# A change to a kernel

A Trainium2 kernel in raw Bass. Each change is traced through the code before it is run; then its result is given, and at the end why.

## The inputs

The reference program's inputs, by name, type and shape:

~~~text
x: float32 [256, 512]
src: int32 [4352]
dst: int32 [4352]
edge_weight: float32 [4352]
L0_gnn_W: float32 [512, 512]
L0_gnn_b: float32 [512]
L0_mix_W_qkv: float32 [512, 1536]
L0_mix_random_matrix: float32 [64, 32]
L0_mix_W_out: float32 [512, 512]
L0_mix_b_out: float32 [512]
L0_ffn_Wg: float32 [512, 8]
L0_ffn_bg: float32 [8]
L0_ffn_W1: float32 [8, 512, 64]
L0_ffn_b1: float32 [8, 64]
L0_ffn_W2: float32 [8, 64, 512]
L0_ffn_b2: float32 [8, 512]
L1_gnn_weight: float32 [512, 512]
L1_gnn_bias: float32 [512]
L1_mix_w_qkv: float32 [1536, 512]
L1_mix_b_qkv: float32 [1536]
L1_mix_w_proj: float32 [512, 512]
L1_mix_b_proj: float32 [512]
L1_mix_w_feat: float32 [256, 512]
L1_ffn_ln1_g: float32 [512]
L1_ffn_ln1_b: float32 [512]
L1_ffn_Wr: float32 [512, 64]
L1_ffn_codebook: float32 [64, 64]
L1_ffn_W1: float32 [64, 512, 64]
L1_ffn_b1: float32 [64, 64]
L1_ffn_W2: float32 [64, 64, 512]
L1_ffn_b2: float32 [64, 512]
L1_ffn_Ws1: float32 [512, 1024]
L1_ffn_bs1: float32 [1024]
L1_ffn_Ws2: float32 [1024, 512]
L1_ffn_bs2: float32 [512]
L1_ffn_ffln_g: float32 [512]
L1_ffn_ffln_b: float32 [512]
L1_ffn_Wf1: float32 [512, 64]
L1_ffn_bf1: float32 [64]
L1_ffn_Wf2: float32 [64, 512]
L1_ffn_bf2: float32 [512]
~~~

## The kernel

This version passes the check below. Parts that the changes do not touch are left out, as marked.

~~~python
from contextlib import ExitStack
import numpy as np
import concourse.bass as bass
from concourse import mybir
ALU = mybir.AluOpType
ACT = mybir.ActivationFunctionType
F32 = mybir.dt.float32
F32R = mybir.dt.float32r
F16 = mybir.dt.float16
I32 = mybir.dt.int32
U32 = mybir.dt.uint32
P = 128
T = 256
D = 512
# ... lines 15 to 17 left out
ET = EDGES // P
HEADS = 8
HD = D // HEADS
FD = HD // 2
E0 = 8
E1 = 64
DFF = 64
M1 = 256
SHARED_GROUPS = 2
GROUPS = SHARED_GROUPS + E1 * DFF // D
UNITS = P * DFF // D
# ... lines 29 to 34 left out
VW = D // 2 + 2
# ... lines 36 to 45 left out
V0, GNN0, OUT0, UP0, DOWN0, GNN1, K1, Q1, V1, PROJ1, FFN1 = range(11)
# ... lines 47 to 71 left out
SM_R, SM_WG = 0, HD
SMALL = HD + KT * E0
ST_FEAT, ST_RF = 0, KT * M1
ST_F = ST_RF + KT * E1
# ... lines 76 to 82 stand in the diff
SECOND = (("k1", 2), ("q1", 2))
PAIR = (("k1", 1), ("q1", 1))
ELU = (("q", 1), ("k", 1))
LN = (("ln0", 2), ("ln1", 2), ("ln2", 2), ("ln3", 2), ("ln5", 2))
# ... lines 87 to 108 left out
    before = 0
# ... lines 110 to 114 left out
def nth(name, n):
    return series(name)[1] + n
# ... lines 117 to 122 left out
def gnn_kernel(nc, x, edges, stream, cols, small, bg, rows0, rows1, codebook, b2_0, b2_1, wf2, out):
    with ExitStack() as ctx:
        def sb(name, shape, dt=F32):
            return ctx.enter_context(nc.sbuf_tensor(name, shape, dt))
        sems = {}
        def sem(name):
            name = series(name)[0]
            if name not in sems:
                sems[name] = ctx.enter_context(nc.semaphore(name))
            return sems[name]
        bank = [ctx.enter_context(nc.psum_tensor(f"bank{i}", [P, 512], F32)) for i in range(8)]
# ... lines 134 to 139 left out
        base = sb("base", [P, NT, D])
        xn = sb("xn", [P, NT, D])
        xT_hi = sb("xT_hi", [P, 1024], F32R)
        xT_lo = sb("xT_lo", [P, 1024], F32R)
        v_hi = sb("v_hi", [P, NT * 2 * VW], F32R)
        v_lo = sb("v_lo", [P, NT * 2 * VW], F32R)
        pr_hi = sb("proj_hi", [P, 1024], F32R)
# ... lines 147 to 152 stand in the diff
        kf_lo = sb("kf_lo", [P, 512], F32R)
        fa = sb("fa", [P, 1024])
        fb = sb("fb", [P, 1024])
        adj_hi = sb("adj_hi", [P, 2, 512], F32R)
        adj_lo = sb("adj_lo", [P, 2, 512], F32R)
        sel = sb("sel", [P, (GROUPS - SHARED_GROUPS) * P], F16)
# ... lines 159 to 165 stand in the diff
        bgs = sb("bgs", [P, E0])
        ident = sb("ident", [P, P])
        iota = sb("iota", [P, T])
        blockmask = sb("blockmask", [P, 256])
        edge_i = sb("edge_i", [P, 3, ET], I32)
        edge_f = sb("edge_f", [P, 2, ET])
        ew_hi = sb("ew_hi", [P, ET], F32R)
# ... lines 173 to 179 stand in the diff
        mv = sb("mv", [P, NT, 2])
        ve = sb("ve", [P, NT])
# ... lines 182 to 186 left out
        lg = sb("logits", [P, NT, E1])
        pe_ = sb("expl", [P, NT, E0])
        top = sb("top", [P, NT, 8])
        topi = sb("topi", [P, NT, 8], U32)
        topf = sb("topf", [P, NT, 8])
# ... lines 192 to 199 stand in the diff
        deg = sb("deg", [P, NT])
        degr = sb("degr", [P, NT])
# ... lines 202 to 218 left out
        def values(t, tt, at=0, to=D // 2):
# ... lines 220 to 224 left out
        ewf = edge_i[:, 2, :].bitcast(F32)
        @block.sync
        def _(sp):
            sp.dma_start(edge_i[:, 2, :], edges[:, 2, :]).then_inc(sem("ew_in"), 16)
            sp.dma_start(smr[:, :], small).then_inc(sem("small_in"), 16)
            def load_piece(n, m):
                a = slice(m * D, (m + 1) * D)
                sp.dma_start(raw[:, n, a], stream[n, :, a]).then_inc(sem(f"piece{n}{m}_in"), 16)
            load_piece(0, 0)
            load_piece(0, 1)
            for tt in range(NT):
                sp.dma_start(xs[:, tt, :], x[tt * P:(tt + 1) * P, :]).then_inc(sem(f"x{tt}_in"), 16)
            load_piece(0, 2)
            load_piece(0, 3)
            def load(r, lap=None):
                if r >= RAWS + UNSPLIT:
                    sp.wait_ge(sem("raw_used"), at(r - RAWS - UNSPLIT + 1, lap, BODY))
                elif r >= RAWS:
                    sp.wait_ge(sem("fold_done"), nth("fold_done", 2 * (r - RAWS) + 2))
                sp.dma_start(raw[:, r % RAWS, :], stream[at(r, lap, BODY)]).then_inc(sem(f"raw_in{r % RAWS}"), 16)
            for m in range(KT):
# ... lines 246 to 255 stand in the diff
            for r in range(3, steady):
                load(r)
                if r == 10:
                    sp.wait_ge(sem("o_done"), nth("o_done", 2))
                    sp.dma_start(rows[:, ROW_V1, :], rows1[ROW_V1, :].partition_broadcast(P))\
                      .then_inc(sem("v1_row_in"), 16)
# ... lines 262 to 267 stand in the diff
            with sp.Fori(0, LAPS) as lap:
                for k in range(BODY):
                    load(steady + k, lap)
            sp.wait_ge(sem("y_done"), 2)
            sp.dma_start(out[0:P, :], xs[:, 0, :]).then_inc(sem("stored"), 16)
            for h in range(2):
                a = slice(h * 256, (h + 1) * 256)
                sp.wait_ge(sem("y_done"), 3 + h)
                sp.dma_start(out[P:2 * P, a], xs[:, 1, a]).then_inc(sem("stored"), 16)
            sp.wait_ge(sem("stored"), 16 * 3)
        @block.gpsimd
        def _(pool):
            pool.memset(mhalf[:, :], -0.5).then_inc(sem("mhalf_made"), 1)
            pool.memset(ident[:, :], 0.0).then_inc(sem("zeroed"), 1)
            pool.iota(iota[:, :], [[1, T]], 0, 0, allow_small_or_imprecise_dtypes=True).then_inc(sem("iota_made"), 1)
            pool.wait_ge(sem("zeroed"), 1)
            pool.affine_select(out=ident[:, :], in_=ident[:, :], compare_op=ALU.not_equal, fill=1.0, base=0,
                               pattern=[[-1, P]], channel_multiplier=1).then_inc(sem("ident_made"), 1)
            def rsqrt(tag):
                pool.wait_ge(sem("mhalf_made"), 1)
                for tt in range(NT):
                    pool.wait_ge(sem(f"{tag}_var"), nth(f"{tag}_var", tt + 1))
# ... lines 290 to 302 stand in the diff
                for n, row in enumerate((ROW_GNN1, ROW_PROJ1)):
                    for tt in range(NT):
                        if n == 0:
                            pool.wait_ge(sem("x2"), tt + 1)
                        else:
                            pool.wait_ge(sem("base1"), tt + 1)
                        pool.tensor_tensor(base[:, tt, :], (base if n else xs)[:, tt, :], rows[:, row, :],
                                           ALU.add).then_inc(sem("base1"), 1)
            pool.wait_ge(sem("fold_done"), nth("fold_done", 4))
            pool.iota(iota2[:, :], [[0, 2], [1, E1]], 0, 0,
                      allow_small_or_imprecise_dtypes=True).then_inc(sem("iota2_made"), 1)
# ... lines 314 to 326 left out
        def weights_ready(eng, i, lap=None):
            eng.wait_ge(sem("raw_used"), at(raw_index(i) - UNSPLIT + 1, lap, BODY))
        @block.tensor
        def _(pe):
            def mm3(o, a_hi, a_lo, b_hi, b_lo, first, last):
                pe.matmul(o, a_hi, b_hi, start=first, stop=False)
                pe.matmul(o, a_hi, b_lo, start=False, stop=False)
                return pe.matmul(o, a_lo, b_hi, start=False, stop=last)
            def early(o, parts, late, first=True):
                for k, (a_hi, a_lo, b_hi, b_lo) in enumerate(parts):
                    pe.matmul(o, a_hi, b_hi, start=(first and k == 0), stop=False)
                    if late == "a":
                        pe.matmul(o, a_hi, b_lo, start=False, stop=False)
                    else:
                        pe.matmul(o, a_lo, b_hi, start=False, stop=False)
            def after_low(o, parts, late, event, n):
                pe.wait_ge(sem(event), nth(event, n))
                for k, (a_hi, a_lo, b_hi, b_lo) in enumerate(parts):
                    x, y = (a_lo, b_hi) if late == "a" else (a_hi, b_lo)
                    ins = pe.matmul(o, x, y, start=False, stop=(k == len(parts) - 1))
                return ins
# ... lines 348 to 350 left out
            def token_parts(t_hi, t_lo, i, tt):
                return [(t_hi[:, kt * T + tt * P:kt * T + (tt + 1) * P], t_lo[:, kt * T + tt * P:kt * T + (tt + 1) * P],
                         w_hi[i % SLOTS][:, kt * D:(kt + 1) * D], w_lo[i % SLOTS][:, kt * D:(kt + 1) * D])
                        for kt in range(KT)]
# ... lines 355 to 357 left out
            def turn(tag, tt, halved=False):
                pe.wait_ge(sem(f"{tag}_xn"), nth(f"{tag}_xn", tt + 1))
                for kt in range(KT):
                    b = bank[(4 if halved and kt >= KT // 2 else 6) + tt]
                    ins = pe.transpose(b[:, kt * P:(kt + 1) * P], xn[:, tt, kt * P:(kt + 1) * P], ident[:, :])
                ins.then_inc(sem(f"{tag}_turned"), 1)
# ... lines 364 to 412 left out
                    ins.then_inc(sem("k_done"), 1)
            def key_values(m):
                pe.wait_ge(sem("k_lo"), nth("k_lo", 1))
                pe.wait_ge(sem("v_lo"), nth("v_lo", 2))
# ... lines 417 to 460 left out
            for tt in range(NT):
                for h in range(2):
                    a = slice(tt * P, (tt + 1) * P)
                    pe.matmul(bank[3][:, 384 + 2 * tt:386 + 2 * tt], adj_hi[:, h, a], ones[:, 0:2], start=(h == 0), stop=False)
                    ins = pe.matmul(bank[3][:, 384 + 2 * tt:386 + 2 * tt], adj_lo[:, h, a], ones[:, 0:2], start=False,
# ... lines 466 to 468 left out
            aggregate("agg0_done", 0, 0)
# ... lines 470 to 482 stand in the diff
                    .then_inc(sem("o_done"), 1)
            def spread(tag, g, n, lap=None):
                if g:
                    pe.wait_ge(sem(f"{tag}_act_lo"), at(nth(f"{tag}_act_lo", 2 * g - 2), lap, BODY))
                units = sel[:, n * P:(n + 1) * P] if lap is None else sel[:, bass.ds(lap * (2 * P) + n * P, P)]
# ... lines 488 to 529 left out
            def last_down(tag, i, g):
                weights_ready(pe, i)
                pe.wait_ge(sem("b2_1_lo"), nth("b2_1_lo", 1))
                pe.wait_ge(sem("shares1_lo"), nth("shares1_lo", 1))
# ... lines 534 to 540 stand in the diff
                        if tt == 1 and m == KT // 2:
                            turn_sums(0)
# ... lines 543 to 549 left out
            def logits0(tt):
                pe.wait_ge(sem("ln1_full"), tt + 1)
                for kt in range(KT):
                    a = slice(kt * T + tt * P, kt * T + (tt + 1) * P)
                    b = slice(SM_WG + kt * E0, SM_WG + (kt + 1) * E0)
                    ins = pe.matmul(bank[(4, 1)[tt]][:, 8:16], fb[:, a], smr[:, b], start=(kt == 0),
# ... lines 556 to 562 stand in the diff
            weights_ready(pe, UP0)
            units = [token_parts(xT_hi, xT_lo, UP0, tt) for tt in range(NT)]
            pe.wait_ge(sem("ln1_hi"), nth("ln1_hi", 1))
            early(bank[2][:, :], units[0], "a", False)
            turn("ln1", 1)
# ... lines 568 to 577 stand in the diff
            turn_shares(0)
            turn("h0", 0)
            after_low(bank[3][:, :], units[1], "a", "ln1_lo", 2).then_inc(sem("ffn0_up"), 1)
            turn_shares(1)
            def expert_bias(tt):
# ... lines 583 to 589 stand in the diff
                      for m in range(KT)] for tt in range(NT)]
            expert_bias(0)
            pe.wait_ge(sem("h0_hi"), nth("h0_hi", 1))
            early(bank[0][:, :], units[0], "a", False)
            turn("h0", 1)
            after_low(bank[0][:, :], units[0], "a", "h0_lo", 1).then_inc(sem("ffn0_out"), 1)
# ... lines 596 to 608 stand in the diff
                a = slice(ST_F + kt * 64, ST_F + (kt + 1) * 64)
# ... lines 610 to 617 stand in the diff
            def turned_out(tag, banks, i):
                weights_ready(pe, i)
# ... lines 620 to 701 left out
            units = [token_parts(xT_hi, xT_lo, FFN1, tt) for tt in range(NT)]
# ... lines 703 to 791 left out
        def _(act):
# ... lines 793 to 795 left out
            def high_block(i, lap=None):
# ... lines 797 to 801 left out
                act.activation(w_hi[i % SLOTS][:, :], raw[:, r % RAWS, :], ACT.Copy).then_inc(sem("hi_cut"), 1)
            def high_static():
                r = RAW_STATIC
                act.wait_ge(sem(f"raw_in{r % RAWS}"), nth(f"raw_in{r % RAWS}", 16 * (r // RAWS + 1)))
                act.activation(st_hi[:, :], raw[:, r % RAWS, 0:STATIC], ACT.Copy).then_inc(sem("static_hi_cut"), 1)
            def high(tag, o, i, wait, n, scale=1.0):
                act.wait_ge(sem(wait), nth(wait, n))
                act.activation(o, i, ACT.Copy, scale=scale).then_inc(sem(f"{tag}_hi"), 1)
# ... lines 810 to 817 left out
            def copy_units(tt):
                act.wait_ge(sem("units0"), tt + 1)
                act.activation(xn[:, tt, :], bank[2 + tt][:, :], ACT.Copy)\
                   .then_inc(sem("units0_full"), 1)
            def high_fold(n, h):
                high("fold", folded(wide_hi, n, h), bank[2 + 2 * n + h][:, :].rearrange("p (m c) -> p m c", m=2),
                     "fold_done", 2 * n + h + 1)
# ... lines 825 to 836 stand in the diff
                    high_turned("ln0", xT_hi, j - 8)
# ... lines 838 to 848 left out
                if j == 23:
                    high("k", kf_hi[:, :], xn[:, 1, :], "k_f", 1)
                if j in (25, 29):
# ... lines 852 to 858 stand in the diff
                high("adj", adj_hi[:, h, :], bank[h][:, :], "hot_used", ET)
            high("kv", wide_hi[:, 0:2 * ZW], fb[:, 0:2 * ZW], "ksums", 2)
            high("pr_b", pr_hi[:, D:2 * D], bank[7][:, :], "g_b_done", 1)
# ... lines 862 to 866 left out
            for tt in range(NT):
                act.wait_ge(sem("ln1_turned"), nth("ln1_turned", tt + 1))
                act.activation(tile_of(fb, tt), tile_of_bank(6 + tt), ACT.Copy).then_inc(sem("ln1_full"), 1)
# ... lines 870 to 876 stand in the diff
                act.activation(pe_[:, tt, 0:E0], lg[:, tt, 0:E0], ACT.Exp, bias=wk[:, tt, 0:1],
                               accum_out=wk[:, tt, 1:2]).then_inc(sem("sum0"), 1)
            def hidden(tag, func, g, col, lap=None):
                for j in range(2):
# ... lines 881 to 883 left out
                    for mm in range(2):
                        c = col + 4 * g + 2 * j + mm
                        bias = colsb[:, c:c + 1] if lap is None else colsb[:, bass.ds(lap * 8 + c, 1)]
                        act.activation(fa[:, j * 512 + mm * T:j * 512 + (mm + 1) * T],
# ... lines 888 to 894 stand in the diff
            for tt in range(NT):
                high_turned("ln2", xT_hi, tt)
            high_block(8)
            for tt in range(NT):
                high("sup", pr_hi[:, tt * D:(tt + 1) * D], bank[tt][:, :], "s_done", tt + 1)
# ... lines 900 to 943 left out
            act.activation(rT[:, :], bank[4][0:64, 0:T], ACT.Copy).then_inc(sem("rT"), 1)
# ... lines 945 to 949 left out
            for tt in range(NT):
                act.wait_ge(sem("negmax1"), nth("negmax1", tt + 1))
                act.activation(wk[:, tt, 2:4], top[:, tt, 0:2], ACT.Exp, bias=wk[:, tt, 0:1],
                               accum_out=wk[:, tt, 1:2]).then_inc(sem("sum1"), 1)
# ... lines 954 to 966 left out
            for n in range(STEADY + (LAPS - 1) * BODY, len(FFN1_ORDER)):
                ffn1_step(n, None, FFN1 + n + SLOTS < BLOCKS)
# ... lines 969 to 975 stand in the diff
            def copy_turned(tt, h):
                act.wait_ge(sem("sums_turned"), tt + 1)
                act.activation(fa[:, 2 * h * T:2 * (h + 1) * T].rearrange("p (k t) -> p k t", k=2)[:, :, tt * P:(tt + 1) * P],
                               bank[(6, 4)[h] + tt][:, 2 * h * P:2 * (h + 1) * P].rearrange("p (k t) -> p k t", k=2),
                               ACT.Copy).then_inc(sem("sums_act"), 1)
# ... lines 981 to 999 left out
        def _(dve):
            def stats(tag, tile, tt, event, n):
# ... lines 1002 to 1006 left out
                if tag == "ln3":
                    dve.tensor_scalar(ve2[:, tt:tt + 1], mv[:, tt, 1:2], 1.0 + LN_EPS, LN_EPS * LN_EPS, ALU.mult,
                                      ALU.add).then_inc(sem("normed_var"), 1)
                dve.tensor_scalar(ve[:, tt:tt + 1], mv[:, tt, 1:2], LN_EPS, None, ALU.add)\
                   .then_inc(sem(f"{tag}_var"), 1)
            def normalize(tag, tile, tt, out):
                dve.wait_ge(sem(f"{tag}_rstd"), nth(f"{tag}_rstd", tt + 1))
                dve.tensor_scalar(out, tile, mv[:, tt, 0:1], rstd[:, tt:tt + 1], ALU.subtract,
                                  ALU.mult).then_inc(sem(f"{tag}_xn"), 1)
            def low(tag, o, i, hi, n=1):
                dve.wait_ge(sem(f"{tag}_hi"), nth(f"{tag}_hi", n))
                dve.tensor_tensor(o, i, f32(hi), ALU.subtract).then_inc(sem(f"{tag}_lo"), 1)
# ... lines 1019 to 1036 left out
            xn_tiles = [xn[:, tt, :] for tt in range(NT)]
            fa_tiles = [fa[:, tt * D:(tt + 1) * D] for tt in range(NT)]
# ... lines 1039 to 1044 stand in the diff
                                  0.0, None, ALU.mult).then_inc(sem("value_ones"), 1)
            for q in range(4):
                dve.memset(pcol[32 * q:32 * q + 32, 1:2], float(q))
            dve.memset(pcol[0:64, 3:4], 1.0)
            dve.memset(pcol[64:P, 3:4], 1.0 / LO_SCALE).then_inc(sem("pcol_made"), 1)
# ... lines 1050 to 1053 left out
            def hot_source(j):
                if j >= HOTS:
                    dve.wait_ge(sem("hot_used"), j - HOTS + 1)
                dve.tensor_scalar(hots[j % HOTS][:, T:2 * T], iota[:, :], edge_f[:, 0, j:j + 1], None,
                                  ALU.is_equal).then_inc(sem("hot_src"), 1)
            def hot_target(j):
                return dve.tensor_scalar(hots[j % HOTS][:, 0:T], iota[:, :], edge_f[:, 1, j:j + 1], None, ALU.is_equal)
            def hot_rest(j):
                return dve.tensor_scalar(hots[j % HOTS][:, 3 * T:4 * T], iota[:, :], edge_f[:, 0, j:j + 1],
                                         ew_lo[:, j:j + 1], ALU.is_equal, ALU.mult)
            hot_source(0)
# ... lines 1065 to 1071 stand in the diff
            def low_fold(n, h):
                low("fold", folded(wide_lo, n, h), bank[2 + 2 * n + h][:, :].rearrange("p (m c) -> p m c", m=2),
                    folded(wide_hi, n, h), 2 * n + h + 1)
            for j in range(ET):
# ... lines 1076 to 1084 left out
                    normalize("ln0", x_tiles[j - 6], j - 6, xn_tiles[j - 6])
                if j in (10, 11):
# ... lines 1087 to 1105 stand in the diff
                    dve.wait_ge(sem("q_done"), nth("q_done", 1))
                    dve.tensor_scalar(fa[:, 0:512], bank[2][:, :], 0.0, None, ALU.min).then_inc(sem("q_min"), 1)
                if j == 21:
                    dve.wait_ge(sem("q_exp"), 1)
                    dve.scalar_tensor_tensor(out=fb[:, 0:512], in0=bank[2][:, :], scalar=0.0, in1=fa[:, 512:1024],
                                             op0=ALU.max, op1=ALU.add).then_inc(sem("q_f"), 1)
                if j == 22:
                    dve.wait_ge(sem("k_done"), nth("k_done", 1))
                    dve.tensor_scalar(fb[:, 512:1024], bank[3][:, :], 0.0, None, ALU.min).then_inc(sem("k_min"), 1)
                    low("q", qf_lo[:, :], fb[:, 0:512], qf_hi[:, :])
                if j == 23:
                    dve.wait_ge(sem("k_exp"), nth("k_exp", 1))
                    dve.scalar_tensor_tensor(out=xn[:, 1, :], in0=bank[3][:, :], scalar=0.0, in1=xn[:, 0, :],
                                             op0=ALU.max, op1=ALU.add).then_inc(sem("k_f"), 1)
# ... lines 1120 to 1128 left out
            dve.wait_ge(sem("blockmask"), 1)
            dve.wait_ge(sem("q_lo"), nth("q_lo", 1))
            for m in range(2):
                dve.tensor_tensor(fb[:, m * ZW:m * ZW + 256], bank[2 + m][:, 0:256], blockmask[:, :],
                                  ALU.mult).then_inc(sem("kv_f"), 1)
                dve.tensor_tensor(fb[:, m * ZW + 256:(m + 1) * ZW], blockmask[:, 0:256:HD],
                                  bank[2 + m][:, 256:257].to_broadcast([P, 4]), ALU.mult).then_inc(sem("ksums"), 1)
# ... lines 1136 to 1143 stand in the diff
                if tt == 1:
                    dve.wait_ge(sem("deg_done"), 1)
                for m in range(2):
                    dve.tensor_scalar(nrm[:, tt, 4 * m:4 * m + 4], z_banks[tt][m][:, 256:ZW], NORM_EPS, None,
                                      ALU.add).then_inc(sem("nrm"), 1)
# ... lines 1149 to 1164 left out
            for tt in range(NT):
                dve.wait_ge(sem("agg0_done"), nth("agg0_done", tt + 1))
                dve.scalar_tensor_tensor(out=base[:, tt, :], in0=bank[tt][:, :], scalar=degr[:, tt:tt + 1],
                                         in1=xs[:, tt, :], op0=ALU.mult, op1=ALU.add).then_inc(sem("mixed0"), 1)
# ... lines 1169 to 1172 left out
            for tt in range(NT):
                dve.wait_ge(sem("o_done"), nth("o_done", tt + 1))
                dve.wait_ge(sem("mixed0"), tt + 1)
                dve.tensor_tensor(xs[:, tt, :], bank[2 + tt][:, :], base[:, tt, :], ALU.add).then_inc(sem("x1"), 1)
# ... lines 1177 to 1180 left out
            def select(n, tt, k):
# ... lines 1182 to 1184 left out
                dve.tensor_scalar(wk[:, tt, 0:1], top[:, tt, 0:1], -1.0, None, ALU.mult).then_inc(sem(f"negmax{n}"), 1)
                dve.max_index(topi[:, tt, :], top[:, tt, :], lg[:, tt, 0:w]).then_inc(sem(f"topi{n}"), 1)
                dve.wait_ge(sem(f"topi{n}"), nth(f"topi{n}", tt + 1))
                dve.tensor_copy(topf[:, tt, 0:k], topi[:, tt, 0:k]).then_inc(sem(f"topf{n}"), 1)
            def spread_halves(n, b):
                dve.wait_ge(sem(f"comb{n}_turned"), nth(f"comb{n}_turned", 1))
                dve.tensor_scalar(combT16[64:P, :], b[64:P, 0:T], LO_SCALE, None, ALU.mult)\
                   .then_inc(sem(f"comb{n}_hi"), 1)
                dve.tensor_copy(combT16[0:64, :], b[0:64, 0:T])
                dve.wait_ge(sem(f"comb{n}_hi"), nth(f"comb{n}_hi", 1))
                dve.scalar_tensor_tensor(out=combT16[64:P, :], in0=b[64:P, 0:T], scalar=LO_SCALE,
                                         in1=combT16[64:P, :], op0=ALU.mult, op1=ALU.subtract)\
                   .then_inc(sem(f"comb{n}_16"), 1)
            dve.wait_ge(sem("bg_in"), 16)
            dve.wait_ge(sem("iota2_made"), 1)
            def gate_pick(tt):
                dve.wait_ge(sem("lg0_done"), nth("lg0_done", tt + 1))
                dve.tensor_tensor(lg[:, tt, 0:E0], bank[(4, 1)[tt]][:, 8:16], bgs[:, :],
                                  ALU.add).then_inc(sem("lg0"), 1)
                dve.wait_ge(sem("lg0"), tt + 1)
                select(0, tt, 1)
            def gate_weight(tt):
                dve.wait_ge(sem("sum0"), tt + 1)
# ... lines 1208 to 1215 stand in the diff
                dve.wait_ge(sem("ln1_turned"), nth("ln1_turned", tt + 1))
                dve.scalar_tensor_tensor(out=xn[:, tt, :].rearrange("p (e c) -> p e c", e=E0),
                                         in0=bank[2 + tt][:, :].rearrange("p (e c) -> p e c", e=E0), scalar=0.0,
# ... lines 1219 to 1225 stand in the diff
            gated_units(0)
            gate_pick(1)
# ... lines 1228 to 1234 stand in the diff
            low_shares0(1)
            def hidden(tag, g, routed, lap=None):
                for j in range(2):
# ... lines 1238 to 1260 left out
                    dve.tensor_copy(wide_hi[:, o], fb[:, a]).then_inc(sem(f"{tag}_act_hi"), 1)
# ... lines 1262 to 1265 left out
            for tt in range(NT):
                dve.wait_ge(sem("ffn0_out"), tt + 1)
                dve.tensor_tensor(xs[:, tt, :], bank[tt][:, :], xs[:, tt, :], ALU.add).then_inc(sem("x2"), 1)
                stats("ln2", x_tiles[tt], tt, "x2", tt + 1)
# ... lines 1270 to 1273 left out
                normalize("ln2", x_tiles[tt], tt, xn_tiles[tt])
# ... lines 1275 to 1279 left out
            dve.tensor_tensor(wf1s[:, :, :],
                              raw[:, RAW_STATIC % RAWS, ST_F:ST_F + KT * 64].rearrange("p (k c) -> p k c", k=KT),
                              colsb[:, COL_FF_G:COL_FF_G + KT].unsqueeze(2).to_broadcast([P, KT, 64]),
                              ALU.mult).then_inc(sem("static_scaled"), 1)
            dve.tensor_tensor(colsb[0:64, COL_BF1:COL_BF1 + 1], colsb[0:64, COL_BF1:COL_BF1 + 1], bank[4][0:64, 0:1],
                              ALU.add).then_inc(sem("f1_bias"), 1)
            low_block(7)
            low_static()
            for tt in range(NT):
                low("sup", pr_lo[:, tt * D:(tt + 1) * D], bank[tt][:, :], pr_hi[:, tt * D:(tt + 1) * D], tt + 1)
            dve.wait_ge(sem("cols_in"), 16)
            def negative_norms(n, name):
# ... lines 1292 to 1302 stand in the diff
                    low(name, wide_lo[:, o], f[:, a], wide_hi[:, o], h + 1)
                dve.wait_ge(sem(f"{name}_sq"), nth(f"{name}_sq", 2))
                dve.tensor_tensor(sq[:, 0:512], sq[:, 0:512], sq[:, 512:1024], ALU.add).then_inc(sem(f"{name}_sum"), 1)
                dve.wait_ge(sem(f"{name}_sum"), nth(f"{name}_sum", 1))
                dve.tensor_tensor(sq[:, 0:T], sq[:, 0:T], sq[:, T:2 * T], ALU.add).then_inc(sem(f"{name}_sum"), 1)
# ... lines 1308 to 1334 left out
            def mixed1(tt):
                dve.wait_ge(sem("agg1_done"), nth("agg1_done", tt + 1))
                dve.wait_ge(sem("base1"), 4)
                dve.tensor_tensor(base[:, tt, :], bank[tt][:, :], base[:, tt, :], ALU.add).then_inc(sem("mixed1"), 1)
# ... lines 1339 to 1384 left out
            for tt in range(NT):
                dve.wait_ge(sem("ln3_rstd"), nth("ln3_rstd", tt + 1))
                dve.tensor_scalar(gain[:, tt:tt + 1], rstd[:, tt:tt + 1], 1.0, None, ALU.add)
                dve.tensor_scalar(shift[:, tt:tt + 1], mv[:, tt, 0:1], rstd[:, tt:tt + 1], -1.0, ALU.mult,
                                  ALU.mult).then_inc(sem("shift"), 1)
# ... lines 1390 to 1396 left out
            dve.tensor_scalar(lg[:, :, :], bank[5][:, 0:NT * E1].rearrange("p (t e) -> p t e", t=NT), 1.0 / TEMP,
                              None, ALU.mult).then_inc(sem("lg1"), 1)
# ... lines 1399 to 1409 left out
            for tt in range(NT):
                dve.wait_ge(sem("sum1"), nth("sum1", tt + 1))
                dve.reciprocal(wk[:, tt, 4:5], wk[:, tt, 1:2]).then_inc(sem("score1"), 1)
# ... lines 1413 to 1417 left out
                for k, c in enumerate((comb, comb2)):
                    dve.tensor_scalar(c[:, tt, :], iota2[:, :], topf[:, tt, k:k + 1], wk[:, tt, 5 + k:6 + k],
                                      ALU.is_equal, ALU.mult).then_inc(sem("picked"), 1)
                dve.wait_ge(sem("picked"), 2 * tt + 2)
                dve.tensor_tensor(comb[:, tt, :], comb[:, tt, :], comb2[:, tt, :], ALU.add).then_inc(sem("comb1"), 1)
# ... lines 1423 to 1430 left out
            for n in range(STEADY + (LAPS - 1) * BODY, len(FFN1_ORDER)):
# ... lines 1432 to 1438 stand in the diff
            def copy_turned(tt):
# ... lines 1440 to 1443 left out
            def scaled(tt):
                dve.wait_ge(sem("scales_copied"), tt + 1)
                dve.wait_ge(sem("f1_done"), tt + 1)
                dve.tensor_tensor(rows[0:64, 0, tt * P:(tt + 1) * P], bank[2 + tt][0:64, 0:P],
                                  rows[0:64, 1, tt * P:(tt + 1) * P], ALU.mult).then_inc(sem("f1_scaled"), 1)
            def residual(tt):
                dve.wait_ge(sem("base2"), 2)
                dve.tensor_tensor(base[:, tt, :], base[:, tt, :], xn[:, tt, :], ALU.add).then_inc(sem("base3"), 1)
# ... lines 1452 to 1458 left out
            for n, (b, tt, c0, c1) in enumerate(((4, 0, 0, D // 2), (6, 0, D // 2, D), (5, 1, 0, D // 2),
# ... lines 1460 to 1462 left out
                dve.tensor_tensor(xs[:, tt, c0:c1], bank[b][:, 0:c1 - c0], base[:, tt, c0:c1],
                                  ALU.add).then_inc(sem("y_done"), 1)
# ... lines 1465 to 1469 left out
def kernel(**inputs):
# ... lines 1471 to 1495 left out
    rows0 = np.zeros((UNIT_ROW + 1, D), np.float32)
    rows0[0], rows0[1], rows0[UNIT_ROW] = w["L0_gnn_b"], w["L0_mix_b_out"], w["L0_ffn_b1"].reshape(E0 * DFF)
    b1 = np.concatenate([interleaved(b[:, :, None]) for b in w["L1_ffn_b1"].reshape(-1, D // DFF, DFF)])
    for at, v in ((COL_LN_G, w["L1_ffn_ln1_g"]), (COL_LN_B, w["L1_ffn_ln1_b"]),
                  (COL_FF_G, w["L1_ffn_ffln_g"]), (COL_FF_B, w["L1_ffn_ffln_b"]), (COL_BK, w["L1_mix_b_qkv"][0:D]),
                  (COL_BQ, w["L1_mix_b_qkv"][D:2 * D]), (COL_B1, w["L1_ffn_bs1"]), (COL_B1 + 8, b1)):
# ... lines 1502 to 1525 left out
~~~

## The check

Each version is built for the chip and then run in the instruction-level simulator with its race detector on. The run must end, and the outputs must be finite and agree with the reference within bounds. A version can fail by a data race, a semaphore race, a deadlock, NaN or inf, wrong values, a read of memory that it has not written, or a refusal by the build. The simulator fills memory that was never written with NaN and refuses most reads of bytes that still belong to an earlier tile.

## Change 1, to the kernel above

~~~diff
--- before.py
+++ after.py
@@ -76,7 +76,9 @@
 STATIC = ST_F
 ROW_GNN1, ROW_PROJ1 = 0, 1
 ROW_V1 = 2
-UNIT_ROW = 32
+UNIT_ROW = 2
+REST_ROW = 32
+STACK = REST_ROW + UNIT_ROW + 1
 NORMS = (("ln0", 2), ("z", 2), ("ln1", 2), ("h0", 2), ("ln2", 2), ("ln4", 2))
 B2 = (("b2_0", 1), ("b2_1", 1))
 SHARES = (("shares0", 2), ("shares1", 1))
@@ -147,6 +149,7 @@
         pr_lo = sb("proj_lo", [P, 1024], F32R)
         wide_hi = sb("wide_hi", [P, 2048], F32R)
         wide_lo = sb("wide_lo", [P, 2048], F32R)
+        pick = wide_hi[0:64, 1536:1536 + 2 * P].rearrange("p (n t) -> p n t", n=2)
         qf_hi = sb("qf_hi", [P, 512], F32R)
         qf_lo = sb("qf_lo", [P, 512], F32R)
         kf_hi = sb("kf_hi", [P, 512], F32R)
@@ -159,7 +162,7 @@
         rows = sb("rows", [P, 3, D])
         colsb = sb("colsb", [P, COLS])
         smr = sb("small_raw", [P, SMALL])
-        b2s = sb("b2s", [E1 + 1, D])
+        b2s = sb("b2s", [96, D])
         wf2s = sb("wf2s", [P, D])
         wf1s = sb("wf1s", [P, KT, 64])
         cbs = sb("cbs", [64, E1])
@@ -173,7 +176,7 @@
         ew_lo = sb("ew_lo", [P, ET])
         ones = sb("ones", [P, P], F32R)
         ones32 = sb("ones32", [P, 2])
-        pcol = sb("pcol", [P, 4])
+        pcol = sb("pcol", [P, 5])
         mhalf = sb("mhalf", [P, 2])
         warm = sb("warm", [P, 2])
         st = sb("bnst", [P, NT, 6])
@@ -192,8 +195,8 @@
         wk = sb("wk", [P, NT, 8])
         comb = sb("comb", [P, NT, P])
         comb2 = fb[:, D:D + NT * P].rearrange("p (n e) -> p n e", n=NT)
-        b2_hi, b2_lo = v_hi[0:E1 + 1, 0:D], v_lo[0:E1 + 1, 0:D]
-        cT_hi, cT_lo = v_hi[0:E1 + 1, D:D + T], v_lo[0:E1 + 1, D:D + T]
+        b2_hi, b2_lo = v_hi[0:P, 0:D], v_lo[0:E1 + 1, 0:D]
+        cT_hi, cT_lo = v_hi[0:P, D:D + T], v_lo[0:E1 + 1, D:D + T]
         combT16 = iota[:, 0:T // 2].bitcast(F16)
         rT = fb[0:64, 0:T]
         iota2 = smr[:, 0:64].bitcast(F16)
@@ -246,10 +249,13 @@
                 load_piece(1, m)
             sp.dma_start(bgs[:, :], bg[0, :].partition_broadcast(P)).then_inc(sem("bg_in"), 16)
             sp.dma_start(colsb[:, :], cols).then_inc(sem("cols_in"), 16)
-            sp.dma_start(rows[0:UNIT_ROW + 1, ROW_V1, :], rows0).then_inc(sem("rows0_in"), 16)
+            sp.wait_ge(sem("cleared"), 1)
+            for a in (0, REST_ROW):
+                sp.dma_start(rows[a:a + UNIT_ROW + 1, ROW_V1, :], rows0).then_inc(sem("rows0_in"), 16)
             load(2)
-            sp.dma_start(b2s[0:E0, :], b2_0).then_inc(sem("b2_0_in"), 16)
-            sp.dma_start(b2s[E1:E1 + 1, :], rows1[3:4, :]).then_inc(sem("shared_in"), 16)
+            sp.wait_ge(sem("cleared"), 2)
+            for a in (0, 32, 64):
+                sp.dma_start(b2s[a:a + E0, :], b2_0).then_inc(sem("b2_0_in"), 16)
             sp.dma_start(cbs[:, :], codebook).then_inc(sem("codebook_in"), 16)
             sp.dma_start(rows[:, 0:2, :], rows1[0:2, :].partition_broadcast(P)).then_inc(sem("rows1_in"), 16)
             steady = N_RAW - LAPS * BODY
@@ -262,6 +268,7 @@
                 if r == 14:
                     sp.wait_ge(sem("ffn0_out"), 2)
                     sp.dma_start(b2s[0:E1, :], b2_1).then_inc(sem("b2_1_in"), 16)
+                    sp.dma_start(b2s[E1:E1 + 1, :], rows1[3:4, :]).then_inc(sem("shared_in"), 16)
                     sp.wait_ge(sem("wf2_zero"), 1)
                     sp.dma_start(wf2s[0:64, :], wf2).then_inc(sem("wf2_in"), 16)
                     sp.dma_start(wf2s[64:65, :], rows1[4:5, :]).then_inc(sem("wf2_in"), 16)
@@ -290,13 +297,11 @@
                     pool.tensor_tensor(rstd[:, tt:tt + 1], ve[:, tt:tt + 1], mhalf[:, 0:1],
                                        ALU.pow).then_inc(sem(f"{tag}_rstd"), 1)
             pool.iota(pcol[:, 0:1], [[0, 1]], 0, 1, allow_small_or_imprecise_dtypes=True).then_inc(sem("pidx_made"), 1)
-            pool.iota(blockmask[:, :], [[1, 4], [0, HD]], 0, 0,
-                      allow_small_or_imprecise_dtypes=True).then_inc(sem("heads_made"), 1)
-            pool.iota(sel[:, :], [[1, E1], [0, UNITS]], 0, 0,
-                      allow_small_or_imprecise_dtypes=True).then_inc(sem("experts_made"), 1)
-            pool.wait_ge(sem("experts_made"), 1)
+            pool.wait_ge(sem("pidx_made"), 1)
             pool.memset(wf2s[64:P, :], 0.0).then_inc(sem("wf2_zero"), 1)
             pool.wait_ge(sem("wf2_zero"), 1)
+            pool.memset(comb[:, :, :], 0.0).then_inc(sem("comb_zero"), 1)
+            pool.wait_ge(sem("comb_zero"), 1)
             rsqrt("ln0")
             def base1():
                 pool.wait_ge(sem("rows1_in"), 16)
@@ -470,13 +475,13 @@
             for tt in range(NT):
                 turn("z", tt)
             aggregate("agg0_done", 0, 1)
-            def row_sum(b, k):
-                pe.matmul(b[:, :], ones[k, :], wide_hi[k, 1024:1024 + D], start=True, stop=False)
-                pe.matmul(b[:, :], ones[k, :], wide_lo[k, 1024:1024 + D], start=False, stop=False)
+            def row_sum(b, n):
+                pe.wait_ge(sem("picks"), 4)
+                pe.matmul(b[:, :], pick[0:STACK, n, :], wide_hi[0:STACK, 1024:1024 + D], start=True, stop=False)
             weights_ready(pe, OUT0)
             pe.wait_ge(sem("rows_lo"), nth("rows_lo", 1))
             for tt in range(NT):
-                row_sum(bank[2 + tt], slice(0, 2))
+                row_sum(bank[2 + tt], 0)
             for tt in range(NT):
                 pe.wait_ge(sem("z_hi"), nth("z_hi", tt + 1))
                 grouped(bank[2 + tt][:, :], token_parts(v_hi, v_lo, OUT0, tt), "a", "z_lo", tt + 1, False)\
@@ -534,7 +539,7 @@
                 pe.wait_ge(sem("shared_row"), 1)
                 def biases(tt):
                     a = slice(tt * P, (tt + 1) * P)
-                    mm3(bank[tt][:, :], cT_hi[:, a], cT_lo[:, a], b2_hi[:, :], b2_lo[:, :], False, False)
+                    mm3(bank[tt][:, :], cT_hi[0:E1 + 1, a], cT_lo[:, a], b2_hi[0:E1 + 1, :], b2_lo[:, :], False, False)
                 biases(0)
                 for tt in range(NT):
                     for m in range(KT):
@@ -556,7 +561,7 @@
                                     stop=(kt == KT - 1))
                 ins.then_inc(sem("lg0_done"), 1)
             pe.wait_ge(sem("x1"), 1)
-            row_sum(bank[2], slice(UNIT_ROW, UNIT_ROW + 1))
+            row_sum(bank[2], 1)
             turn("ln1", 0)
             keep_clock(3, 0, adj_hi[:, 0, :])
             logits0(0)
@@ -568,10 +573,10 @@
             after_low(bank[2][:, :], units[0], "a", "ln1_lo", 1).then_inc(sem("ffn0_up"), 1)
             def turn_shares(tt):
                 pe.wait_ge(sem("comb0"), tt + 1)
-                pe.transpose(bank[(5, 4)[tt]][0:E0, 0:P], comb[:, tt, 0:E0], ident[:, :])\
+                pe.transpose(bank[(5, 4)[tt]][0:96, 0:P], comb[:, tt, 0:96], ident[:, :])\
                   .then_inc(sem("comb0_turned"), 1)
             pe.wait_ge(sem("x1"), 2)
-            row_sum(bank[3], slice(UNIT_ROW, UNIT_ROW + 1))
+            row_sum(bank[3], 1)
             logits0(1)
             pe.wait_ge(sem("ln1_hi"), nth("ln1_hi", 2))
             early(bank[3][:, :], units[1], "a", False)
@@ -583,7 +588,7 @@
                 a = slice(tt * P, (tt + 1) * P)
                 pe.wait_ge(sem("b2_0_lo"), 1)
                 pe.wait_ge(sem("shares0_lo"), tt + 1)
-                mm3(bank[tt][:, :], cT_hi[0:E0, a], cT_lo[0:E0, a], b2_hi[0:E0, :], b2_lo[0:E0, :], True, False)
+                pe.matmul(bank[tt][:, :], cT_hi[0:96, a], b2_hi[0:96, :], start=True, stop=False)
             weights_ready(pe, DOWN0)
             units = [[(wide_hi[:, m * T + tt * P:m * T + (tt + 1) * P], wide_lo[:, m * T + tt * P:m * T + (tt + 1) * P],
                        w_hi[DOWN0 % SLOTS][:, m * D:(m + 1) * D], w_lo[DOWN0 % SLOTS][:, m * D:(m + 1) * D])
@@ -596,13 +601,8 @@
             expert_bias(1)
             pe.wait_ge(sem("h0_hi"), nth("h0_hi", 2))
             early(bank[1][:, :], units[1], "a", False)
+            after_low(bank[1][:, :], units[1], "a", "h0_lo", 2).then_inc(sem("ffn0_out"), 1)
             turn("ln2", 0)
-            after_low(bank[1][:, :], units[1], "a", "h0_lo", 2).then_inc(sem("ffn0_out"), 1)
-            pe.wait_ge(sem("x2"), 1)
-            weights_ready(pe, GNN1)
-            first = token_parts(xT_hi, xT_lo, GNN1, 0)
-            pe.wait_ge(sem("ln2_hi"), nth("ln2_hi", 1))
-            early(bank[0][:, :], first, "a")
             pe.wait_ge(sem("cols_in"), 16)
             pe.wait_ge(sem(f"raw_in{RAW_STATIC % RAWS}"), raw_count(RAW_STATIC))
             for kt in range(KT):
@@ -610,8 +610,13 @@
                 ins = pe.matmul(bank[4][0:64, 0:1], raw[:, RAW_STATIC % RAWS, a], colsb[:, COL_FF_B + kt:COL_FF_B + kt + 1],
                                 start=(kt == 0), stop=(kt == KT - 1))
             ins.then_inc(sem("shift_done"), 1)
+            pe.wait_ge(sem("x2"), 1)
+            weights_ready(pe, GNN1)
+            first = token_parts(xT_hi, xT_lo, GNN1, 0)
+            pe.wait_ge(sem("ln2_hi"), nth("ln2_hi", 1))
+            early(bank[0][:, :], first, "a")
+            turn("ln2", 1)
             after_low(bank[0][:, :], first, "a", "ln2_lo", 1).then_inc(sem("s_done"), 1)
-            turn("ln2", 1)
             pe.wait_ge(sem("ln2_hi"), nth("ln2_hi", 2))
             pe.wait_ge(sem("x2"), 2)
             grouped(bank[1][:, :], token_parts(xT_hi, xT_lo, GNN1, 1), "a", "ln2_lo", 2).then_inc(sem("s_done"), 1)
@@ -825,12 +830,15 @@
             def elu_exp(name, i, o):
                 act.wait_ge(sem(f"{name}_min"), nth(f"{name}_min", 1))
                 act.activation(o, i, ACT.Exp).then_inc(sem(f"{name}_exp"), 1)
-            act.wait_ge(sem("ew_cut"), 2)
+            act.wait_ge(sem("ew_in"), 16)
+            act.activation(ew_hi[:, :], ewf, ACT.Copy).then_inc(sem("ew_cut"), 1)
+            act.wait_ge(sem("ew_cut"), 1)
             for j in range(ET):
                 act.wait_ge(sem("hot_src"), j + 1)
                 hot = hots[j % HOTS]
                 ins = act.activation(hot[:, 2 * T:3 * T], f32(hot[:, T:2 * T]), ACT.Copy, scale=f32(ew_hi[:, j:j + 1]))
                 if j in ACT_LO:
+                    act.wait_ge(sem("ew_cut"), 2)
                     ins = act.activation(hot[:, 3 * T:4 * T], f32(hot[:, T:2 * T]), ACT.Copy, scale=ew_lo[:, j:j + 1])
                 ins.then_inc(sem("hot_w"), 1)
                 if j in (8, 9):
@@ -852,7 +860,7 @@
                     tt = (j - 25) // 4
                     high("v", values(v_hi, tt), halves(bank[4 + tt]), "v_done", tt + 1)
                 if j == 30:
-                    high("rows", wide_hi[0:UNIT_ROW + 1, 1024:1024 + D], rows[0:UNIT_ROW + 1, ROW_V1, :], "rows0_in", 16)
+                    high("rows", wide_hi[0:STACK, 1024:1024 + D], rows[0:STACK, ROW_V1, :], "rows0_in", 32)
                 if j == 31:
                     high("pr_a", pr_hi[:, 0:D], bank[6][:, :], "g_a_done", 1)
             for h in range(2):
@@ -870,7 +878,7 @@
                 high_turned("ln1", xT_hi, tt)
                 if tt == 0:
                     act.wait_ge(sem("o_done"), nth("o_done", 2))
-                    high("b2_0", b2_hi[0:E0, :], b2s[0:E0, :], "b2_0_in", 16)
+                    high("b2_0", b2_hi[0:96, :], b2s[0:96, :], "b2_0_in", 48)
                     high_block(6)
             for tt in range(NT):
                 act.wait_ge(sem("negmax0"), tt + 1)
@@ -888,7 +896,7 @@
                                        bank[(2 if g else 6) + j][:, mm * T:(mm + 1) * T], func,
                                        bias=bias).then_inc(sem(f"{tag}_act"), 1)
             for tt in range(NT):
-                high("shares0", cT_hi[0:E0, tt * P:(tt + 1) * P], bank[(5, 4)[tt]][0:E0, 0:P], "comb0_turned", tt + 1)
+                high("shares0", cT_hi[0:96, tt * P:(tt + 1) * P], bank[(5, 4)[tt]][0:96, 0:P], "comb0_turned", tt + 1)
                 high_turned("h0", wide_hi, tt)
             act.wait_ge(sem("cols_in"), 16)
             high_block(7)
@@ -969,7 +977,7 @@
                 if n == STEADY + (LAPS - 1) * BODY:
                     high("shares1", cT_hi[0:E1, :], bank[4][0:E1, 0:T], "comb1_16", 1)
                     act.wait_ge(sem("shared_in"), 16)
-                    high("b2_1", b2_hi[:, :], b2s[:, :], "b2_1_in", 16)
+                    high("b2_1", b2_hi[0:E1 + 1, :], b2s[0:E1 + 1, :], "b2_1_in", 16)
             def copy_sums(tt):
                 act.wait_ge(sem("ffn1_out"), tt + 1)
                 act.activation(xn[:, tt, :], bank[tt][:, :], ACT.Copy).then_inc(sem("sums"), 1)
@@ -1039,6 +1047,8 @@
             dve.memset(ones32[:, :], 1.0).then_inc(sem("ones32_made"), 1)
             dve.wait_ge(sem("ones32_made"), 1)
             dve.tensor_copy(ones[:, :], ones32[:, 0:1].to_broadcast([P, P])).then_inc(sem("ones_made"), 1)
+            dve.memset(rows[0:64, ROW_V1, :], 0.0).then_inc(sem("cleared"), 1)
+            dve.memset(b2s[:, :], 0.0).then_inc(sem("cleared"), 1)
             for tt in range(NT):
                 dve.tensor_copy(values(v_hi, tt, D // 2, VW), ones32[:, 0:1].unsqueeze(2).to_broadcast([P, 2, 2]))
                 dve.tensor_scalar(values(v_lo, tt, D // 2, VW), ones32[:, 0:1].unsqueeze(2).to_broadcast([P, 2, 2]),
@@ -1065,7 +1075,6 @@
             hot_target(0)
             hot_source(1)
             dve.wait_ge(sem("ew_in"), 16)
-            dve.tensor_copy(ew_hi[:, :], ewf).then_inc(sem("ew_cut"), 1)
             dve.wait_ge(sem("ew_cut"), 1)
             dve.tensor_tensor(ew_lo[:, :], ewf, f32(ew_hi[:, :]), ALU.subtract).then_inc(sem("ew_cut"), 1)
             dve.wait_ge(sem("ew_cut"), 2)
@@ -1087,19 +1096,21 @@
                     low_turned("ln0", xT_lo, xT_hi, j - 10)
                 if j in (11, 13, 15, 17):
                     low_fold((j - 11) // 4, (j - 11) // 2 % 2)
+                if j == 26:
+                    dve.wait_ge(sem("pidx_made"), 1)
+                    for a in (0, REST_ROW):
+                        dve.tensor_scalar(pcol[a:a + 32, 4:5], pcol[a:a + 32, 0:1], -float(a), None,
+                                          ALU.add).then_inc(sem("picks"), 1)
                 if j == 27:
-                    dve.wait_ge(sem("heads_made"), 1)
+                    dve.wait_ge(sem("picks"), 2)
+                    dve.wait_ge(sem("k_done"), nth("k_done", 1))
+                    for n, cmp in enumerate((ALU.is_lt, ALU.is_equal)):
+                        dve.tensor_scalar(pick[:, n, :], pcol[0:64, 4:5].to_broadcast([64, P]), float(UNIT_ROW), None,
+                                          cmp).then_inc(sem("picks"), 1)
                     dve.wait_ge(sem("pcol_made"), 1)
-                    dve.tensor_scalar(blockmask[:, :], blockmask[:, :], pcol[:, 1:2], None,
+                    dve.tensor_scalar(blockmask[:, :].rearrange("p (n c) -> p n c", n=4),
+                                      iota[:, 0:4].unsqueeze(2).to_broadcast([P, 4, HD]), pcol[:, 1:2], None,
                                       ALU.is_equal).then_inc(sem("blockmask"), 1)
-                if j == 28:
-                    dve.wait_ge(sem("pidx_made"), 1)
-                    dve.tensor_copy(pcol[0:64, 2:3], pcol[0:64, 0:1])
-                    dve.wait_ge(sem("experts_made"), 1)
-                    dve.tensor_scalar(pcol[64:P, 2:3], pcol[64:P, 0:1], -64.0, None, ALU.add).then_inc(sem("pmod"), 1)
-                    dve.wait_ge(sem("pmod"), 1)
-                    dve.tensor_scalar(sel[:, :], sel[:, :], pcol[:, 2:3], pcol[:, 3:4], ALU.is_equal,
-                                      ALU.mult).then_inc(sem("sel_made"), 1)
                 if j in (14, 22):
                     low_block((14, 22).index(j))
                 if j == 20:
@@ -1136,8 +1147,8 @@
             for h in range(2):
                 low("adj", adj_lo[:, h, :], bank[h][:, :], adj_hi[:, h, :], h + 1)
             low("kv", wide_lo[:, 0:2 * ZW], fb[:, 0:2 * ZW], wide_hi[:, 0:2 * ZW])
-            low("rows", wide_lo[0:UNIT_ROW + 1, 1024:1024 + D], rows[0:UNIT_ROW + 1, ROW_V1, :],
-                wide_hi[0:UNIT_ROW + 1, 1024:1024 + D])
+            low("rows", wide_hi[REST_ROW:STACK, 1024:1024 + D], rows[REST_ROW:STACK, ROW_V1, :],
+                wide_hi[REST_ROW:STACK, 1024:1024 + D])
             low("pr_b", pr_lo[:, D:2 * D], bank[7][:, :], pr_hi[:, D:2 * D])
             for tt in range(NT):
                 dve.wait_ge(sem("z_done"), nth("z_done", tt + 1))
@@ -1208,8 +1219,10 @@
                 dve.reciprocal(wk[:, tt, 2:3], wk[:, tt, 1:2]).then_inc(sem("score0"), 1)
                 dve.wait_ge(sem("score0"), tt + 1)
                 dve.wait_ge(sem("topf0"), tt + 1)
-                dve.tensor_scalar(comb[:, tt, 0:E0], iota2[:, 0:E0], topf[:, tt, 0:1], wk[:, tt, 2:3], ALU.is_equal,
-                                  ALU.mult).then_inc(sem("comb0"), 1)
+                dve.wait_ge(sem("comb_zero"), 1)
+                dve.tensor_scalar(comb[:, tt, 0:96].rearrange("p (n e) -> p n e", n=3)[:, :, 0:E0],
+                                  iota2[:, 0:E0].unsqueeze(1).to_broadcast([P, 3, E0]), topf[:, tt, 0:1], wk[:, tt, 2:3],
+                                  ALU.is_equal, ALU.mult).then_inc(sem("comb0"), 1)
             def gated_units(tt):
                 dve.wait_ge(sem("ffn0_up"), tt + 1)
                 dve.wait_ge(sem("comb0"), tt + 1)
@@ -1219,7 +1232,7 @@
                                          in1=comb[:, tt, 0:E0].unsqueeze(2).to_broadcast([P, E0, DFF]),
                                          op0=ALU.max, op1=ALU.mult).then_inc(sem("h0_xn"), 1)
             gate_pick(0)
-            low("b2_0", b2_lo[0:E0, :], b2s[0:E0, :], b2_hi[0:E0, :])
+            low("b2_0", b2_hi[32:64, :], b2s[32:64, :], b2_hi[32:64, :])
             low_block(4)
             low_ln1(1)
             gate_weight(0)
@@ -1228,7 +1241,7 @@
             gate_weight(1)
             def low_shares0(tt):
                 a = slice(tt * P, (tt + 1) * P)
-                low("shares0", cT_lo[0:E0, a], bank[(5, 4)[tt]][0:E0, 0:P], cT_hi[0:E0, a], tt + 1)
+                low("shares0", cT_hi[64:96, a], bank[(5, 4)[tt]][64:96, 0:P], cT_hi[64:96, a], tt + 1)
             low_shares0(0)
             low_turned("h0", wide_lo, wide_hi, 0)
             gated_units(1)
@@ -1292,11 +1305,21 @@
                 dve.wait_ge(sem(f"{name}_norm"), nth(f"{name}_norm", 1))
                 dve.tensor_scalar(nrm[:, n, 0:2], bank[7][:, 8 * n:8 * n + 2], -0.5, None,
                                   ALU.mult).then_inc(sem(f"{name}_nb"), 1)
+            def expert_rows():
+                dve.wait_ge(sem("pidx_made"), 1)
+                dve.tensor_copy(pcol[0:64, 2:3], pcol[0:64, 0:1])
+                dve.tensor_scalar(pcol[64:P, 2:3], pcol[64:P, 0:1], -64.0, None, ALU.add).then_inc(sem("pmod"), 1)
+                dve.wait_ge(sem("pmod"), 1)
+                dve.tensor_scalar(sel[:, :].rearrange("p (e u) -> p e u", e=E1),
+                                  iota[:, 0:E1].unsqueeze(2).to_broadcast([P, E1, UNITS]), pcol[:, 2:3], pcol[:, 3:4],
+                                  ALU.is_equal, ALU.mult).then_inc(sem("sel_made"), 1)
             for name, n, f, sq, col in (("k1", 0, fa, flat(xn), COL_BK), ("q1", 1, fb, fa, COL_BQ)):
                 dve.wait_ge(sem(f"{name}_done"), nth(f"{name}_done", 1))
                 for m in range(2):
                     dve.tensor_scalar(f[:, m * T:(m + 1) * T], bank[2 + 2 * n][:, m * T:(m + 1) * T],
                                       colsb[:, col + m:col + m + 1], None, ALU.add).then_inc(sem(f"{name}_f"), 1)
+                if n == 0:
+                    expert_rows()
                 for h in range(2):
                     a = slice(h * 512, (h + 1) * 512)
                     o = slice(n * 1024 + h * 512, n * 1024 + (h + 1) * 512)
@@ -1432,7 +1455,7 @@
                 ffn1_step(n, None, FFN1 + n + SLOTS < BLOCKS)
                 if n == STEADY + (LAPS - 1) * BODY:
                     low("shares1", cT_lo[0:E1, :], bank[4][0:E1, 0:T], cT_hi[0:E1, :])
-                    low("b2_1", b2_lo[:, :], b2s[:, :], b2_hi[:, :])
+                    low("b2_1", b2_lo[:, :], b2s[0:E1 + 1, :], b2_hi[0:E1 + 1, :])
                     one = ones32[E1:E1 + 1, 0:1].to_broadcast([1, T])
                     dve.tensor_scalar(cT_hi[E1:E1 + 1, :], one, SHARED_SCALE, None, ALU.mult)
                     dve.tensor_scalar(cT_lo[E1:E1 + 1, :], one, 0.0, None, ALU.mult).then_inc(sem("shared_row"), 1)
~~~

### Trace

1. Hunks in order.
 - Constants: UNIT_ROW 32 to 2, REST_ROW 32, STACK 35.
 - `pick` is a view of wide_hi[0:64, 1536:1792].
 - b2s grows to 96 rows, pcol to 5 columns. b2_hi and cT_hi are views over 128 partitions of v_hi.
 - SP: waits on `cleared`, two rows0 loads, three b2_0 loads, `shared_in` moved to r == 14.
 - Pool: the iotas of blockmask and sel go; a memset of comb with `comb_zero` comes.
 - PE: `row_sum` is one matmul, `biases` slices its views, shares transpose to 96 partitions, `expert_bias` is one matmul, and the `ln2` turns and the shift matmul move.
 - ACT: ew_hi is cut here; widths of `rows`, `b2_0`, `shares0` and `b2_1` change.
 - DVE: two clears, `picks`, blockmask and sel built from iota, in-place lows, three copies of comb.

2. Rows. `dve.memset(rows[0:64, ROW_V1, :], 0.0)` raises `cleared` to 1, and SP waits for 1 before loading three rows at partitions 0 and 32. Could the second memset meet the first wait? The Trainium skill's PSUM page gives VectorE a strict FIFO, and the increment fires on completion, so 1 means the first memset. ACT waits for 32, both loads at 16 each, so it reads a complete stack: rows 0-2 and 32-34 loaded, 3-31 zero. The later broadcast into ROW_V1 waits for `o_done` 2; the output matmuls wait for `rows_lo`, which follows `rows_hi`. Both readers are finished.

3. Does row_sum give the same sum? ACT writes wide_hi[0:35, 1024:1536]. The low subtracts in place at partitions 32:35, leaving the rest there. pcol column 4 is p for 0-31 and p-32 for 32-63. Selector 0 is index < 2: partitions 0, 1, 32, 33. Selector 1 is index == 2: partitions 2 and 34. The product over 35 partitions is high plus rest, as the two old matmuls gave. Partition starts are 0 and 32, and both SBUF inputs of the subtraction start at 32.

4. Do the selectors overwrite live data? Four fold tiles of 512 columns fill wide_hi, so 1536:1792 is fold space. DVE waits for `k_done` before writing `pick`, and has waited for it at j == 22 already, so no new cycle arises. What that matmul reads is not shown; the body of k is left out. ACT's `kv` takes columns 0:520, `rows` 1024:1536 and h0 0:1024, all clear of `pick`. The next writer of 1536 is q1's cut, long after the last row_sum. PE waits for `picks` 4, two increments at j 26 and two at 27.

5. Are pcol's bytes written? Column 0 comes from the Pool iota and `pidx_made` is waited for. Column 4 covers partitions 0:64, and `picks` 2 is waited for before it is read. Columns 1 and 3 have `pcol_made`, waited for before blockmask uses column 1.

6. ew_hi. ACT waits for `ew_in`, writes ew_hi, increments to 1, and waits for 1 itself before using it as scale. DVE waits for 1, makes ew_lo and increments to 2; ACT waits for 2 before a scale from ew_lo. DVE cannot supply the first increment because it waits for it. ACT's first `hot_src` comes from DVE before DVE's `ew_cut` wait. No cycle.

7. b2s. The memset covers 96 rows and SP waits for `cleared` 2. The three loads put eight rows at 0, 32 and 64; `b2_0_in` reaches 48 and ACT waits for 48. Could this disturb `b2_1_in` if the two names shared one semaphore? B2 lists counts of 1, not 16, and the table that maps suffixes is left out, so nothing printed shows sharing. Row 64 is reloaded by `shared_in` only after `ffn0_out` 2, which follows `b2_0_lo`; ACT waits for `shared_in` before reading 65 rows.

8. Expert bias. comb is cleared by Pool and `comb_zero` is waited for before DVE writes columns 0:8, 32:40 and 64:72. The broadcast of iota2 has shape [128, 3, 8], as the output. Transposed, cT rows are weights in three bands; the low turns band 64:96 into the rest. b2 bands are high, low, high, since the in-place low is on 32:64. The matmul gives hi·hi + hi·lo + lo·hi, the three terms of mm3. Rows between are zero on both sides, so no unwritten byte enters. v_hi is free: ACT waits for `o_done` 2 first.

9. Banks 5 and 4 for the transposes. PE's second one waits for `comb0` 2, so gate 0 has already read bank[4][:, 8:16]. ACT reads after `comb0_turned`, DVE after `shares0_hi`. Different engines on one bank are thereby ordered.

10. PE reorder. The shift matmul writes bank[4][0:64, 0:1]; `expert_bias(1)` has waited for `shares0_lo` 2, so the readers of bank 4 are done. Does the static wait now block its own load? SP may need `ffn0_out` 2 at r == 14, and both increments now precede the shift. The first GNN1 matmuls that moved behind it carry no increment. `turn("ln2", 1)` before the `ln2_lo` wait needs `ln2_xn` 2, which needs `ffn0_out` 2. Bank 7 was read for `h0_lo` 2, waited for earlier. bank[0] restarts after `x2` 1. No cycle.

11. Blockmask: iota[:, 0:4] repeated 64 times is 0..3 per head, the old iota's values, compared with the same column. Sel: 64 × 16 = 1024 columns. `expert_rows` runs in k1 and reads iota[:, 0:64]; combT16 overlays these bytes, but `spread_halves` for layer 1 comes later on DVE, behind its wait for `comb1_turned`. It waits for `pmod` after writing column 2. sel's only printed reader is `spread`; no `sel_made` wait is printed, but layer 1's experts depend on much later DVE results.

12. `biases` uses 65 rows of cT_hi and b2_hi against 65-row low views; layer 1 writes rows 0:64 and row 64 under those names. SBUF grows by one pcol column; b2s adds partitions, not bytes per partition. Semaphores: three new names, two gone.

13. No fault was met in a printed line. The riskiest new access is `pick` inside wide_hi, closed by `dve.wait_ge(sem("k_done"), nth("k_done", 1))` and, for its reader, `pe.wait_ge(sem("picks"), 4)`. What is left open lies in the semaphore table and the k matmuls that are left out. The forecast is that the version passes.

Verdict before the run: it passes the check (chance of passing: 77 in 100).

### Result

The version passed the check.

## Why change 1 passed

A near version failed with a data race:

~~~text
RaceCondition: Serialization hazard (Pool instruction with Q7 core 4 writing SBUF partitions 64-79 then Pool instruction with Q7 core 0 writing SBUF partitions 64-79): the earlier instruction is Pool instruction #10 and engine Pool is only synchronized with Pool instructions through #6 when the current instruction issues; two Q7 cores both reading, or both writing, the same 16 SBUF partitions at the same time can corrupt data and hang the Pool engine (seen on trn2 hardware). Make the Pool engine wait for the earlier instruction's completion before it issues the current one.
Earlier instruction:
[cut]
~~~

From that version to this one:

~~~diff
--- before.py
+++ after.py
@@ -298,6 +298,9 @@
                                        ALU.pow).then_inc(sem(f"{tag}_rstd"), 1)
             pool.iota(pcol[:, 0:1], [[0, 1]], 0, 1, allow_small_or_imprecise_dtypes=True).then_inc(sem("pidx_made"), 1)
+            pool.wait_ge(sem("pidx_made"), 1)
             pool.memset(wf2s[64:P, :], 0.0).then_inc(sem("wf2_zero"), 1)
+            pool.wait_ge(sem("wf2_zero"), 1)
             pool.memset(comb[:, :, :], 0.0).then_inc(sem("comb_zero"), 1)
+            pool.wait_ge(sem("comb_zero"), 1)
             rsqrt("ln0")
             def base1():
~~~

The place most easily broken is the run of Pool instructions. The memset of `wf2s[64:P, :]` starts at partition 64. Q7 cores are counted from the operand's start partition, so core 0 serves partitions 64-79 there. In the full-height `pcol` iota before it and `comb` memset after it, core 4 serves those partitions.

Three waits stand there: `pool.wait_ge(sem("pidx_made"), 1)`, `pool.wait_ge(sem("wf2_zero"), 1)` and `pool.wait_ge(sem("comb_zero"), 1)`; the first two keep apart the neighbours whose start partitions differ. Each holds Pool until the preceding instruction has completed.

The near version lacked all three. Its message has core 4 of Pool instruction #10 writing partitions 64-79, then core 0 writing them, with Pool synchronized only through #6. The pair is likely the iota, then the wf2s memset, because that order puts core 4 before core 0. The memset-then-comb pair would put core 0 first. The buffers differ, so the shared partitions decide, not shared bytes.

The rule comes from the message. The GPSIMD page of the Trainium skill supports its basis: consecutive Pool instructions are no barrier between cores. Which of the other two waits the checker would also demand: not run. In the version before the change, `pool.wait_ge(sem("experts_made"), 1)` stood before the wf2s memset, and the change removes it.

On a chip. No chip run of this version is shown, and a pass in the simulator leaves that open.

The trace in hindsight. The outcome was right, but the trace never examined the Pool order, the real risk. Step 1 lists a Pool memset "with `comb_zero`" and leaves out the three waits; step 8 uses `comb_zero` only for DVE. Step 13 names `pick` as riskiest, which no run ties to a failure.

Step 12's count, "three new names, two gone", is true. New names are `cleared`, `comb_zero` and `picks`, three; gone are `heads_made` and `experts_made`, two, while `rows_lo`, `b2_0_lo` and `shares0_lo` remain. One slip stands in step 1: it lists `b2_1` among ACT's changed widths, but that access covers 65 rows before and after, and only the slice is now written out. No conclusion rests on it.

Steps 4, 7 and 11 rest partly on left-out lines: the k matmuls, the semaphore table and the waits that put `spread` behind sel's writer. The pass settles these doubts for the simulator.

To carry over. When a change removes or adds Pool compute instructions, compare the start partitions of neighbours: where they differ, different Q7 cores can touch the same 16 partitions even in different buffers, so look for a wait on the earlier one's completion.
